# A change to a kernel

A Trainium2 kernel in raw Bass. Each change is traced through the code before it is run; then its result is given, and at the end why.

## The inputs

From the reference program:

~~~python
kernel_name = 'mk_cond_resid_d1_seqx_r4_be2393'
_drawn_inputs = setup_inputs
def setup_inputs(seed: int=0):
    np.random.seed(seed)
    _w = jnp.asarray
    def _rec_inputs():
        import jax
        import jax.numpy as jnp
        _rk = jax.random.key(seed)
        x = -0.000125 + 0.9999 * jax.random.normal(jax.random.fold_in(_rk, 1), (128, 64, 1024), jnp.float32)
        _lenS = 64 - jax.random.randint(jax.random.fold_in(_rk, 7), (128,), 0, max(1, 64 // 4) + 1, jnp.int32)
        _lenS2 = 64 - jax.random.randint(jax.random.fold_in(_rk, 8), (128,), 0, max(1, 64 // 4) + 1, jnp.int32)
        itok_B_6_15 = jax.random.randint(jax.random.fold_in(_rk, 11), (128,), 6, 16, jnp.int32)
        return (x, itok_B_6_15)
    x, itok_B_6_15 = _rec_inputs()
    def _L0_cond_setup():
        import jax, jax.numpy as jnp
        import numpy as np
        B, S, D_IN, D_OUT = (4, 512, 1024, 1024)
        RANK, MAX_LORAS = (16, 32)
        key = jax.random.key(seed)
        ks = jax.random.split(key, 6)
        x = jax.random.normal(ks[0], (B, S, D_IN), dtype=jnp.float32)
        adapter_ids = jax.random.randint(ks[1], (B,), 0, MAX_LORAS)
        base_weight = jax.random.normal(ks[2], (D_OUT, D_IN), dtype=jnp.float32) * D_IN ** (-0.5)
        base_bias = jax.random.normal(ks[3], (D_OUT,), dtype=jnp.float32) * 0.01
        lora_A_w = jax.random.normal(ks[4], (MAX_LORAS, RANK, D_IN), dtype=jnp.float32) * D_IN ** (-0.5)
        lora_B_w = jax.random.normal(ks[5], (MAX_LORAS, D_OUT, RANK), dtype=jnp.float32) * RANK ** (-0.5)
        return {'x': x, 'adapter_ids': adapter_ids, 'base_weight': base_weight, 'base_bias': base_bias, 'lora_A_w': lora_A_w, 'lora_B_w': lora_B_w}
    _L0_cond_all = _L0_cond_setup()
    _L0_cond_in = {k: v for k, v in _L0_cond_all.items() if k in ('base_weight', 'base_bias', 'lora_A_w', 'lora_B_w')}
    del _L0_cond_all
    return {'x': x, 'itok_B_6_15': itok_B_6_15, 'L0_cond_base_weight': _L0_cond_in['base_weight'], 'L0_cond_base_bias': _L0_cond_in['base_bias'], 'L0_cond_lora_A_w': _L0_cond_in['lora_A_w'], 'L0_cond_lora_B_w': _L0_cond_in['lora_B_w']}
def setup_inputs(seed=0):
    import zlib
    import numpy as np
    out = dict(_drawn_inputs(seed))
    spreads = {}
    factors = {'L0_cond_base_bias': 8.0}
    for name, (base, spread) in spreads.items():
        noise = np.random.default_rng([zlib.crc32(name.encode()), seed]).standard_normal(out[name].shape)
        drawn = base * np.exp(spread * noise) if base else spread * noise
        out[name] = jnp.asarray(drawn.astype(out[name].dtype))
    for name, factor in factors.items():
        out[name] = (out[name] * factor).astype(out[name].dtype)
    return out
~~~

## The kernel

This version passes the check below. Lines that stand in the diff are not repeated here, as marked.

~~~python
from contextlib import ExitStack
import concourse.bass as bass
# ... lines 3 to 14 stand in the diff
    NADAPT, R, _ = lora_a.shape
    NQ = P // Q
    DQ = D // NQ
    KT = DQ // Q
# ... lines 19 to 29 stand in the diff
        def sb(name, shape, dt=F32):
            return ctx.enter_context(nc.sbuf_tensor(name, shape, dt))
        def psum(name, shape):
            return ctx.enter_context(nc.psum_tensor(name, shape, F32))
        def sem(name):
# ... lines 35 to 49 stand in the diff
        ident32 = sb("ident32", [P, Q])
        bias_all = sb("bias_all", [P, DOUT])
        result = sb("result", [P, 2, DOUT])
        ids_in = sb("ids_in", [1, NSEQ], I32)
# ... lines 54 to 155 stand in the diff
        @block.gpsimd
# ... lines 157 to 316 stand in the diff
                    b_raw[:, b].rearrange("p s (o r) -> p o s r", r=R),
                ).then_inc(b_is_turned, 1)
            def low_b(t):
                dve.wait_ge(b_high_ready, t + 1)
                nc.vector.tensor_tensor(b_moving[2 * Q:3 * Q, :], b_turned[:, :], b_moving[0:Q, :].bitcast(F32),
# ... lines 322 to 351 stand in the diff
            nc.vector.tensor_scalar(ids_neg[:, :], ids_f[:, :], 0.0, float(NADAPT), ALU.is_lt, ALU.mult).then_inc(ids_step, 1)
            dve.wait_ge(ids_step, 2)
# ... lines 354 to 391 stand in the diff
    import numpy as np
    import concourse.bacc as bacc
    from concourse.bass_utils import run_bass_kernel_spmd
    nc = bacc.Bacc("TRN2", target_bir_lowering=False, num_devices=1)
    arrays, args = {}, []
    for name in _INS:
        a = np.ascontiguousarray(inputs[name])
        arrays[f"in_{name}"] = a
        args.append(nc.dram_tensor(f"in_{name}", a.shape, mybir.dt.from_np(a.dtype), kind="ExternalInput").ap())
    shape = arrays["in_x"].shape
    args.append(nc.dram_tensor("out", shape, F32, kind="ExternalOutput").ap())
    lora_residual(nc, *args)
    ran = run_bass_kernel_spmd(nc, [arrays], core_ids=[0])
    return ran.results[0]["out"]
~~~

## The check

Each version is built for the chip and then run in the instruction-level simulator with its race detector on. The run must end, and the outputs must be finite and agree with the reference within bounds. A version can fail by a data race, a semaphore race, a deadlock, NaN or inf, wrong values, a read of memory that it has not written, or a refusal by the build. The simulator fills memory that was never written with NaN and refuses most reads of bytes that still belong to an earlier tile.

## Change 1, to the kernel above

~~~diff
--- before.py
+++ after.py
@@ -3,12 +3,11 @@
 from concourse import mybir
 P = 128
 Q = 32
-BANK = 512
+GROUP = 256
 ALU = mybir.AluOpType
 F32 = mybir.dt.float32
 F32R = mybir.dt.float32r
 I32 = mybir.dt.int32
-AX_X = mybir.AxisListType.X
 def lora_residual(nc, x, ids, weight, bias, lora_a, lora_b, out):
     NSEQ, S, D = x.shape
     DOUT = weight.shape[0]
@@ -19,11 +18,24 @@
     SPT = P // S
     TILES = NSEQ // SPT
     XB = P // Q
-    ROWS = P + SPT * R
+    NG = DOUT // GROUP
+    PPG = GROUP // P
     NW = DOUT // P
-    NB = DOUT // BANK
     OPT = DOUT // Q
-    assert SPT * R == Q and TILES % 2 == 0 and D == DOUT and OPT == Q
+    SIDE = DOUT - GROUP
+    COLS = DOUT + 2 * Q
+    assert SPT * R == Q and TILES % 2 == 0 and D == DOUT and OPT == Q and NG == 4
+    def at(o):
+        return o if o < SIDE else o + Q
+    A_AT = (SIDE, SIDE + Q + GROUP)
+    PIECES = [
+        [(0, 2 * GROUP, 0, 0), (2 * GROUP, GROUP, 2 * GROUP, 0), (SIDE, GROUP + Q, SIDE, Q)],
+        [(0, 2 * GROUP, 0, 0), (2 * GROUP, GROUP, 2 * GROUP, 0), (SIDE + Q, GROUP + Q, SIDE, 0)],
+    ]
+    H_AT = (0, GROUP)
+    OUT_N = (2 * GROUP, GROUP, GROUP)
+    GROUP_ORDER = [0, NG - 1, 1, 2]
+    PANEL_ORDER = [PPG * g + i for g in GROUP_ORDER for i in range(PPG)]
     x_rows = x.rearrange("n s d -> (n s) d")
     out_rows = out.rearrange("n s d -> (n s) d")
     with ExitStack() as ctx:
@@ -35,15 +47,16 @@
             return ctx.enter_context(nc.semaphore(name))
         w_raw = sb("w_raw", [P, NW, XB, DQ])
         w_turned = sb("w_turned", [P, 2, KT, P])
-        w_high = sb("w_high", [P, KT, DOUT], F32R)
-        w_low = sb("w_low", [P, KT, DOUT], F32R)
-        rows_raw = sb("rows_raw", [P, 2, XB + 1, DQ])
-        turned = sb("turned", [P, KT, ROWS])
-        split = sb("split", [P, 2, 2, KT, ROWS], F32R)
+        w_high = sb("w_high", [P, KT, COLS], F32R)
+        w_low = sb("w_low", [P, KT, COLS], F32R)
+        x_raw = sb("x_raw", [P, 2, XB, DQ])
+        x_turned = sb("x_turned", [P, KT, P])
+        x_split = sb("x_split", [P, 2, 2, KT, P], F32R)
+        a_raw = sb("a_raw", [P, 2, DQ])
+        a_turned = sb("a_turned", [P, KT, Q])
         b_raw = sb("b_raw", [Q, 2, SPT, OPT * R])
         b_turned = sb("b_turned", [Q, DOUT])
         b_moving = sb("b_moving", [P, DOUT], F32R)
-        h_sum = sb("h_sum", [P, Q])
         h_split = sb("h_split", [P, 3, Q], F32R)
         h_stat = sb("h_stat", [P, P], F32R)
         ident = sb("ident", [P, P])
@@ -54,102 +67,116 @@
         ids_f = sb("ids_f", [1, NSEQ])
         ids_neg = sb("ids_neg", [1, NSEQ])
         ids_ok = sb("ids_ok", [1, NSEQ], I32)
-        acc = [[psum(f"acc{b}{n}", [P, BANK]) for n in range(NB)] for b in range(2)]
-        h_acc = [psum(f"h_acc{b}", [P, BANK]) for b in range(2)]
-        h_turned = psum("h_turned", [P, BANK])
+        acc = [[psum(f"acc{b}{n}", [P, 2 * GROUP]) for n in range(3)] for b in range(2)]
+        h_turned = psum("h_turned", [P, 2 * GROUP])
         ids_landed = sem("ids_landed")
         bias_landed = sem("bias_landed")
-        w_landed = [sem(f"w_landed{i}") for i in range(NW)]
-        rows_landed = [sem(f"rows_landed{b}") for b in range(2)]
+        w_landed = [sem(f"w_landed{g}") for g in range(NG)]
+        x_landed = [sem(f"x_landed{b}") for b in range(2)]
+        a_landed = [sem(f"a_landed{b}") for b in range(2)]
         b_landed = [sem(f"b_landed{b}") for b in range(2)]
         stored = [sem(f"stored{b}") for b in range(2)]
         zeroed = sem("zeroed")
+        h_zeroed = sem("h_zeroed")
         ident_ready = sem("ident_ready")
         ids_step = sem("ids_step")
         w_plus_i = sem("w_plus_i")
         w_is_turned = sem("w_is_turned")
         w_high_ready = sem("w_high_ready")
         w_ready = sem("w_ready")
-        rows_turned = sem("rows_turned")
-        high_ready = sem("high_ready")
-        split_ready = sem("split_ready")
-        base_done = sem("base_done")
+        x_is_turned = sem("x_is_turned")
+        x_high_ready = sem("x_high_ready")
+        x_ready = sem("x_ready")
+        a_is_turned = sem("a_is_turned")
+        a_high_ready = sem("a_high_ready")
+        a_ready = sem("a_ready")
+        b_is_turned = sem("b_is_turned")
+        b_high_ready = sem("b_high_ready")
+        b_ready = sem("b_ready")
         h_done = sem("h_done")
-        h_summed = sem("h_summed")
         h_high_ready = sem("h_high_ready")
         h_split_ready = sem("h_split_ready")
         h_is_turned = sem("h_is_turned")
         h_stat_ready = sem("h_stat_ready")
-        b_is_turned = sem("b_is_turned")
-        b_high_ready = sem("b_high_ready")
-        b_ready = sem("b_ready")
+        base_done = sem("base_done")
         lora_done = sem("lora_done")
         result_ready = sem("result_ready")
-        X_DMAS = NQ + NQ * SPT
-        def steps(one_step):
-            def run(eng):
-                with eng.Fori(1, TILES // 2 - 1) as pair:
-                    one_step(2 * pair, 0, pair, True)
-                    one_step(2 * pair + 1, 1, pair, True)
-                one_step(TILES - 2, 0, TILES // 2 - 1, False)
-                one_step(TILES - 1, 1, TILES // 2 - 1, False)
-            return run
+        def from_tile(first, t):
+            return not isinstance(t, int) or t >= first
+        def steps(eng, one_step):
+            with eng.Fori(1, TILES // 2 - 1) as pair:
+                one_step(2 * pair, 0, pair, True, True)
+                one_step(2 * pair + 1, 1, pair, True, True)
+            one_step(TILES - 2, 0, TILES // 2 - 1, False, True)
+            one_step(TILES - 1, 1, TILES // 2 - 1, False, False)
         block = ctx.enter_context(nc.Block())
+        def load_w(eng, g):
+            for q in range(NQ):
+                eng.dma_start(
+                    w_raw[Q * q:Q * q + Q, PPG * g:PPG * g + PPG].rearrange("p i k c -> p (i k) c"),
+                    weight[GROUP * g:GROUP * g + GROUP, DQ * q:DQ * q + DQ].rearrange("(k p) c -> p k c", p=Q),
+                ).then_inc(w_landed[g], 16)
         @block.sync
         def _(sp):
-            def adapter(t, s):
-                return sp.value_load(ids_ok[0:1, bass.ds(SPT * t + s, 1)], min_val=0, max_val=NADAPT - 1)
-            def load_tokens(t, b):
+            def adapters(t):
+                return [sp.value_load(ids_ok[0:1, bass.ds(SPT * t + s, 1)], min_val=0, max_val=NADAPT - 1)
+                        for s in range(SPT)]
+            def load_x(t, b):
+                if from_tile(2, t):
+                    sp.wait_ge(x_is_turned, t - 1)
                 for q in range(NQ):
                     sp.dma_start(
-                        rows_raw[Q * q:Q * q + Q, b, 0:XB, :],
+                        x_raw[Q * q:Q * q + Q, b],
                         x_rows[bass.ds(P * t, P), DQ * q:DQ * q + DQ].rearrange("(k p) c -> p k c", p=Q),
-                    ).then_inc(rows_landed[b], 16)
+                    ).then_inc(x_landed[b], 16)
             def load_a(t, b):
+                chosen = adapters(t)
+                if from_tile(2, t):
+                    sp.wait_ge(a_is_turned, t - 1)
                 for s in range(SPT):
-                    a = adapter(t, s)
                     for q in range(NQ):
                         sp.dma_start(
-                            rows_raw[Q * q + R * s:Q * q + R * s + R, b, XB, :],
-                            lora_a[bass.ds(a, 1), :, DQ * q:DQ * q + DQ].rearrange("a r c -> (a r) c"),
-                        ).then_inc(rows_landed[b], 16)
+                            a_raw[Q * q + R * s:Q * q + R * s + R, b, :],
+                            lora_a[bass.ds(chosen[s], 1), :, DQ * q:DQ * q + DQ].rearrange("a r c -> (a r) c"),
+                        ).then_inc(a_landed[b], 16)
             def load_b(t, b):
-                adapters = [adapter(t, s) for s in range(SPT)]
-                if not isinstance(t, int) or t >= 2:
+                chosen = adapters(t)
+                if from_tile(2, t):
                     sp.wait_ge(b_is_turned, t - 1)
                 for s in range(SPT):
                     sp.dma_start(
                         b_raw[:, b, s, :],
-                        lora_b[bass.ds(adapters[s], 1)].rearrange("a (p o) r -> (a p) (o r)", p=Q),
+                        lora_b[bass.ds(chosen[s], 1)].rearrange("a (p o) r -> (a p) (o r)", p=Q),
                     ).then_inc(b_landed[b], 16)
             def store(t, b):
                 sp.wait_ge(result_ready, t + 1)
                 sp.dma_start(out_rows[bass.ds(P * t, P), :], result[:, b, :]).then_inc(stored[b], 16)
+            load_x(0, 0)
             sp.dma_start(ids_in[:, :], ids.rearrange("(a n) -> a n", a=1)).then_inc(ids_landed, 16)
-            load_tokens(0, 0)
-            load_tokens(1, 1)
+            load_x(1, 1)
             sp.wait_ge(ids_step, 4)
             load_a(0, 0)
             load_a(1, 1)
+            load_w(sp, GROUP_ORDER[2])
+            load_w(sp, GROUP_ORDER[3])
             load_b(0, 0)
             load_b(1, 1)
-            sp.dma_start(bias_all[:, :], bias.rearrange("(a n) -> a n", a=1).partition_broadcast(P)
+            sp.dma_start(bias_all[:, :], bias.rearrange("(a n) -> a n", a=1).to_broadcast([P, DOUT])
                          ).then_inc(bias_landed, 16)
-            for t in range(2):
-                sp.wait_ge(rows_turned, t + 1)
-                load_tokens(t + 2, t)
-                load_a(t + 2, t)
+            load_x(2, 0)
+            load_x(3, 1)
+            load_a(2, 0)
+            load_a(3, 1)
             load_b(2, 0)
             store(0, 0)
-            def step(t, b, pair, full):
-                if full:
-                    sp.wait_ge(rows_turned, t + 1)
-                    load_tokens(t + 2, b)
+            def step(t, b, pair, two_more, one_more):
+                if two_more:
+                    load_x(t + 2, b)
                     load_a(t + 2, b)
-                if full or t == TILES - 2:
+                if one_more:
                     load_b(t + 1, 1 - b)
                 store(t - 1, 1 - b)
-            steps(step)(sp)
+            steps(sp, step)
             store(TILES - 1, 1)
             for b in range(2):
                 sp.wait_ge(stored[b], 16 * (TILES // 2))
@@ -157,160 +184,179 @@
         def _(pool):
             for tile in (ident, ident32):
                 nc.gpsimd.memset(tile[:, :], 0.0).then_inc(zeroed, 1)
+            nc.gpsimd.memset(h_split[:, :, :].bitcast(F32), 0.0).then_inc(h_zeroed, 1)
             pool.wait_ge(zeroed, 2)
-            nc.gpsimd.affine_select(out=ident[:, :], in_=ident[:, :], compare_op=ALU.not_equal, fill=1.0,
-                                    base=0, pattern=[[-1, P]], channel_multiplier=1).then_inc(ident_ready, 1)
             for q in range(NQ):
                 nc.gpsimd.affine_select(out=ident32[:, :], in_=ident32[:, :], compare_op=ALU.not_equal,
                                         fill=1.0, base=-Q * q, pattern=[[-1, Q]],
                                         channel_multiplier=1).then_inc(ident_ready, 1)
-                pool.wait_ge(ident_ready, q + 2)
+                pool.wait_ge(ident_ready, q + 1)
+            nc.gpsimd.affine_select(out=ident[:, :], in_=ident[:, :], compare_op=ALU.not_equal, fill=1.0,
+                                    base=0, pattern=[[-1, P]], channel_multiplier=1).then_inc(ident_ready, 1)
+            for n, i in enumerate(PANEL_ORDER):
+                if n % PPG == 0:
+                    pool.wait_ge(w_landed[i // PPG], 16 * NQ)
+                q, c = P * i // DQ, P * i % DQ
+                for k in range(XB):
+                    diagonal = w_raw[Q * q:Q * q + Q, i, k, c + Q * k:c + Q * k + Q]
+                    nc.gpsimd.tensor_tensor(diagonal, diagonal, ident32[Q * q:Q * q + Q, :],
+                                            ALU.add).then_inc(w_plus_i, 1)
         @block.scalar
         def _(act):
-            def high_rows(t, b):
-                act.wait_ge(rows_turned, t + 1)
-                if not isinstance(t, int) or t >= 2:
+            def high_x(t, b):
+                act.wait_ge(x_is_turned, t + 1)
+                if from_tile(2, t):
                     act.wait_ge(base_done, t - 1)
-                nc.scalar.copy(split[:, b, 0], turned[:, :, :]).then_inc(high_ready, 1)
+                nc.scalar.copy(x_split[:, b, 0], x_turned[:, :, :]).then_inc(x_high_ready, 1)
+            def high_a(t, b):
+                act.wait_ge(a_is_turned, t + 1)
+                if from_tile(2, t):
+                    act.wait_ge(base_done, t - 1)
+                nc.scalar.copy(w_high[:, :, A_AT[b]:A_AT[b] + Q], a_turned[:, :, :]).then_inc(a_high_ready, 1)
             def high_b(t):
                 act.wait_ge(b_is_turned, t + 1)
-                if not isinstance(t, int) or t >= 1:
+                if from_tile(1, t):
                     act.wait_ge(lora_done, t)
                 nc.scalar.copy(b_moving[0:Q, :], b_turned[:, :])
                 nc.scalar.copy(b_moving[Q:2 * Q, :], b_turned[:, :]).then_inc(b_high_ready, 1)
             def copy_h(t):
                 act.wait_ge(h_is_turned, t + 1)
                 nc.scalar.copy(h_stat[0:3 * Q, :], h_turned[0:3 * Q, 0:P]).then_inc(h_stat_ready, 1)
-            def high_w(i):
-                act.wait_ge(w_is_turned, i + 1)
-                nc.scalar.copy(w_high[:, :, P * i:P * i + P], w_turned[:, i % 2]).then_inc(w_high_ready, 1)
-            for i in range(NW):
-                for q in range(NQ):
-                    act.dma_start(
-                        w_raw[Q * q:Q * q + Q, i],
-                        weight[P * i:P * i + P, DQ * q:DQ * q + DQ].rearrange("(k p) c -> p k c", p=Q),
-                    ).then_inc(w_landed[i], 16)
+            def high_w(n):
+                i = PANEL_ORDER[n]
+                act.wait_ge(w_is_turned, n + 1)
+                nc.scalar.copy(w_high[:, :, at(P * i):at(P * i) + P], w_turned[:, n % 2]).then_inc(w_high_ready, 1)
+            load_w(act, GROUP_ORDER[0])
+            load_w(act, GROUP_ORDER[1])
+            high_x(0, 0)
             high_w(0)
-            high_rows(0, 0)
             high_w(1)
-            high_rows(1, 1)
-            for i in range(2, NW):
-                high_w(i)
-                if i == 4:
-                    copy_h(0)
+            high_x(1, 1)
+            high_a(0, 0)
+            high_a(1, 1)
+            for n in range(2, NW):
+                high_w(n)
+            copy_h(0)
             high_b(0)
-            high_rows(2, 0)
+            high_x(2, 0)
+            high_a(2, 0)
             high_b(1)
-            def step(t, b, pair, full):
-                if full or t == TILES - 2:
-                    high_rows(t + 1, 1 - b)
+            def step(t, b, pair, two_more, one_more):
+                if one_more:
+                    high_x(t + 1, 1 - b)
+                    high_a(t + 1, 1 - b)
                 copy_h(t - 1)
                 high_b(t)
-            steps(step)(act)
+            steps(act, step)
             copy_h(TILES - 1)
         @block.tensor
         def _(pe):
-            def h_products(t, b, k):
-                nc.tensor.matmul(h_acc[b][:, 0:2 * Q], split[:, b, 0, k, 0:P], split[:, b, :, k, P:ROWS],
-                                 start=(k == 0), stop=False, skip_group_check=True)
-            def h_products_low(t, b, k):
-                mm = nc.tensor.matmul(h_acc[b][:, 0:Q], split[:, b, 1, k, 0:P], split[:, b, 0, k, P:ROWS],
-                                      start=False, stop=(k == KT - 1), skip_group_check=True)
-                if k == KT - 1:
-                    mm.then_inc(h_done, 1)
+            PASSES = ((0, w_high), (0, w_low), (1, w_high))
             def turn_h(t):
                 pe.wait_ge(h_split_ready, t + 1)
-                nc.tensor.transpose(h_turned[0:3 * Q, 0:P], h_split[:, :, :].bitcast(F32).rearrange("p a c -> p (a c)"),
+                nc.tensor.transpose(h_turned[0:3 * Q, 0:P],
+                                    h_split[:, :, :].bitcast(F32).rearrange("p a c -> p (a c)"),
                                     ident[:, :]).then_inc(h_is_turned, 1)
             def lora(t, b):
                 pe.wait_ge(h_stat_ready, t + 1)
                 pe.wait_ge(b_ready, t + 1)
-                for n in range(NB):
-                    mm = nc.tensor.matmul(acc[b][n][:, :], h_stat[0:3 * Q, :], b_moving[0:3 * Q, BANK * n:BANK * n + BANK],
+                for n, (_, _, first, begin) in enumerate(PIECES[b]):
+                    mm = nc.tensor.matmul(acc[b][n][:, begin:begin + OUT_N[n]], h_stat[0:3 * Q, :],
+                                          b_moving[0:3 * Q, first:first + OUT_N[n]],
                                           start=False, stop=True, skip_group_check=True)
                 mm.then_inc(lora_done, 1)
-            pe.wait_ge(ident_ready, 1)
-            def panel(i, t):
-                n, o = P * i // BANK, P * i % BANK
+            def group(g, t):
+                n = {0: 0, 1: 0, 2: 1, 3: 2}[g]
+                col, width = (PIECES[t][2][0:2] if g == NG - 1 else (GROUP * g, GROUP))
+                begin = GROUP * (g % 2) if n == 0 else 0
                 for k in range(KT):
-                    for lhs, w in ((0, w_high), (0, w_low), (1, w_high)):
-                        mm = nc.tensor.matmul(acc[t][n][:, o:o + P], split[:, t, lhs, k, 0:P],
-                                              w[:, k, P * i:P * i + P],
-                                              start=(o == 0 and k == 0 and lhs == 0 and w is w_high),
+                    for part, w in PASSES:
+                        mm = nc.tensor.matmul(acc[t][n][:, begin:begin + width], x_split[:, t, part, k, :],
+                                              w[:, k, col:col + width],
+                                              start=(begin == 0 and k == 0 and part == 0 and w is w_high),
                                               stop=False, skip_group_check=True)
                 return mm
+            pe.wait_ge(w_ready, PPG)
             for t in range(2):
-                pe.wait_ge(split_ready, t + 1)
-                for k in range(KT):
-                    h_products(t, t, k)
-                    h_products_low(t, t, k)
-            for i in range(NW - 2):
-                pe.wait_ge(w_ready, i + 1)
-                panel(i, 0)
-                panel(i, 1)
-                if i == 2:
-                    turn_h(0)
-            pe.wait_ge(w_ready, NW)
-            panel(NW - 2, 0)
-            panel(NW - 1, 0).then_inc(base_done, 1)
-            panel(NW - 2, 1)
+                pe.wait_ge(x_ready, t + 1)
+                group(GROUP_ORDER[0], t)
+            pe.wait_ge(w_ready, 2 * PPG)
+            for t in range(2):
+                pe.wait_ge(a_ready, t + 1)
+                group(GROUP_ORDER[1], t).then_inc(h_done, 1)
+            pe.wait_ge(w_ready, 3 * PPG)
+            group(GROUP_ORDER[2], 0)
+            group(GROUP_ORDER[2], 1)
+            pe.wait_ge(ident_ready, NQ + 1)
+            turn_h(0)
+            pe.wait_ge(w_ready, 4 * PPG)
+            group(GROUP_ORDER[3], 0).then_inc(base_done, 1)
             lora(0, 0)
-            panel(NW - 1, 1).then_inc(base_done, 1)
-            def step(t, b, pair, full):
-                pe.wait_ge(split_ready, t + 1)
+            group(GROUP_ORDER[3], 1).then_inc(base_done, 1)
+            def step(t, b, pair, two_more, one_more):
+                pe.wait_ge(x_ready, t + 1)
+                pe.wait_ge(a_ready, t + 1)
                 pe.wait_ge(result_ready, t - 1)
                 for k in range(KT):
-                    for n in range(NB):
-                        nc.tensor.matmul(acc[b][n][:, :], split[:, b, 0, k, 0:P], w_high[:, k, BANK * n:BANK * n + BANK],
-                                         start=(k == 0), stop=False, skip_group_check=True)
-                        nc.tensor.matmul(acc[b][n][:, :], split[:, b, 0, k, 0:P], w_low[:, k, BANK * n:BANK * n + BANK],
-                                         start=False, stop=False, skip_group_check=True)
-                    h_products(t, b, k)
-                    h_products_low(t, b, k)
-                    for n in range(NB):
-                        mm = nc.tensor.matmul(acc[b][n][:, :], split[:, b, 1, k, 0:P], w_high[:, k, BANK * n:BANK * n + BANK],
-                                              start=False, stop=False, skip_group_check=True)
+                    for part, w in PASSES:
+                        for n, (col, width, _, _) in enumerate(PIECES[b]):
+                            mm = nc.tensor.matmul(acc[b][n][:, 0:width], x_split[:, b, part, k, :],
+                                                  w[:, k, col:col + width],
+                                                  start=(k == 0 and part == 0 and w is w_high),
+                                                  stop=False, skip_group_check=True)
                     if k == KT - 1:
                         mm.then_inc(base_done, 1)
                     if k == 2:
                         turn_h(t - 1)
                     if k == 4:
                         lora(t - 1, 1 - b)
-            steps(step)(pe)
+            steps(pe, step)
             turn_h(TILES - 1)
             lora(TILES - 1, 1)
         @block.vector
         def _(dve):
-            def turn_rows(t, b, landed):
-                dve.wait_ge(rows_landed[b], 16 * X_DMAS * landed)
-                if not isinstance(t, int) or t >= 1:
-                    dve.wait_ge(high_ready, t)
+            def turn_x(t, b, landed):
+                dve.wait_ge(x_landed[b], 16 * NQ * landed)
+                if from_tile(1, t):
+                    dve.wait_ge(x_high_ready, t)
                 nc.vector.transpose(
-                    turned[:, :, :].rearrange("p j (k c) -> p k j c", c=Q),
-                    rows_raw[:, b].rearrange("p k (j c) -> p k j c", c=Q),
-                ).then_inc(rows_turned, 1)
-            def low_rows(t, b):
-                dve.wait_ge(high_ready, t + 1)
-                nc.vector.tensor_tensor(split[:, b, 1], turned[:, :, :], split[:, b, 0].bitcast(F32),
-                                        ALU.subtract).then_inc(split_ready, 1)
-            def sum_h(t, b):
-                dve.wait_ge(h_done, t + 1)
-                if not isinstance(t, int) or t >= 1:
+                    x_turned[:, :, :].rearrange("p j (k c) -> p k j c", c=Q),
+                    x_raw[:, b].rearrange("p k (j c) -> p k j c", c=Q),
+                ).then_inc(x_is_turned, 1)
+            def low_x(t, b):
+                dve.wait_ge(x_high_ready, t + 1)
+                nc.vector.tensor_tensor(x_split[:, b, 1], x_turned[:, :, :], x_split[:, b, 0].bitcast(F32),
+                                        ALU.subtract).then_inc(x_ready, 1)
+            def turn_a(t, b, landed):
+                dve.wait_ge(a_landed[b], 16 * NQ * SPT * landed)
+                if from_tile(1, t):
+                    dve.wait_ge(a_high_ready, t)
+                nc.vector.transpose(a_turned[:, :, :].rearrange("p j c -> p (j c)"),
+                                    a_raw[:, b, :]).then_inc(a_is_turned, 1)
+            def low_a(t, b):
+                dve.wait_ge(a_high_ready, t + 1)
+                cols = slice(A_AT[b], A_AT[b] + Q)
+                nc.vector.tensor_tensor(w_low[:, :, cols], a_turned[:, :, :], w_high[:, :, cols].bitcast(F32),
+                                        ALU.subtract).then_inc(a_ready, 1)
+            def split_h(t, b):
+                dve.wait_ge(h_done if isinstance(t, int) and t < 2 else base_done, t + 1)
+                if from_tile(1, t):
                     dve.wait_ge(h_is_turned, t)
+                def own(s):
+                    own_h = acc[b][2][S * s:S * s + S, H_AT[b] + R * s:H_AT[b] + R * s + R]
+                    return own_h, h_split[S * s:S * s + S, :, R * s:R * s + R]
                 for s in range(SPT):
-                    nc.vector.tensor_reduce(
-                        h_sum[S * s:S * s + S, R * s:R * s + R],
-                        h_acc[b][S * s:S * s + S, 0:2 * Q].rearrange("p (a c) -> p c a", a=2)[:, R * s:R * s + R, :],
-                        AX_X, ALU.add).then_inc(h_summed, 1)
-                dve.wait_ge(h_summed, SPT * (t + 1))
-                nc.vector.tensor_copy(h_split[:, 0, :], h_sum[:, :])
-                nc.vector.tensor_copy(h_split[:, 2, :], h_sum[:, :]).then_inc(h_high_ready, 1)
-                dve.wait_ge(h_high_ready, t + 1)
-                nc.vector.tensor_tensor(h_split[:, 1, :], h_sum[:, :], h_split[:, 0, :].bitcast(F32),
-                                        ALU.subtract).then_inc(h_split_ready, 1)
+                    own_h, parts = own(s)
+                    for part in (0, 2):
+                        nc.vector.tensor_copy(parts[:, part, :], own_h).then_inc(h_high_ready, 1)
+                dve.wait_ge(h_high_ready, 2 * SPT * (t + 1))
+                for s in range(SPT):
+                    own_h, parts = own(s)
+                    ins = nc.vector.tensor_tensor(parts[:, 1, :], own_h, parts[:, 0, :].bitcast(F32), ALU.subtract)
+                ins.then_inc(h_split_ready, 1)
             def turn_b(t, b, landed):
                 dve.wait_ge(b_landed[b], 16 * SPT * landed)
-                if not isinstance(t, int) or t >= 1:
+                if from_tile(1, t):
                     dve.wait_ge(b_ready, t)
                 nc.vector.transpose(
                     b_turned[:, :].rearrange("p (c o) -> p o c", c=Q),
@@ -322,30 +368,29 @@
                                         ALU.subtract).then_inc(b_ready, 1)
             def finish(t, b, landed):
                 dve.wait_ge(lora_done, t + 1)
-                if not isinstance(t, int) or t >= 2:
+                if from_tile(2, t):
                     dve.wait_ge(stored[b], 16 * landed)
-                for n in range(NB):
-                    ins = nc.vector.tensor_tensor(result[:, b, BANK * n:BANK * n + BANK], acc[b][n][:, :],
-                                                  bias_all[:, BANK * n:BANK * n + BANK], ALU.add)
+                for n, (_, _, first, begin) in enumerate(PIECES[b]):
+                    cols = slice(first, first + OUT_N[n])
+                    ins = nc.vector.tensor_tensor(result[:, b, cols], acc[b][n][:, begin:begin + OUT_N[n]],
+                                                  bias_all[:, cols], ALU.add)
                 ins.then_inc(result_ready, 1)
-            def w_panel(i):
-                dve.wait_ge(w_landed[i], 16 * NQ)
-                q, c = P * i // DQ, P * i % DQ
-                for k in range(XB):
-                    at = w_raw[Q * q:Q * q + Q, i, k, c + Q * k:c + Q * k + Q]
-                    nc.vector.tensor_tensor(at, at, ident32[Q * q:Q * q + Q, :], ALU.add).then_inc(w_plus_i, 1)
-                dve.wait_ge(w_plus_i, XB * (i + 1))
-                if i >= 2:
-                    dve.wait_ge(w_ready, i - 1)
+            def turn_w(n):
+                i = PANEL_ORDER[n]
+                dve.wait_ge(w_plus_i, XB * (n + 1))
+                if n >= 2:
+                    dve.wait_ge(w_ready, n - 1)
                 nc.vector.transpose(
-                    w_turned[:, i % 2].rearrange("p j (k c) -> p k j c", c=Q),
+                    w_turned[:, n % 2].rearrange("p j (k c) -> p k j c", c=Q),
                     w_raw[:, i].rearrange("p k (j c) -> p k j c", c=Q),
                 ).then_inc(w_is_turned, 1)
-            def w_low_panel(i):
-                dve.wait_ge(w_high_ready, i + 1)
-                cols = slice(P * i, P * i + P)
-                nc.vector.tensor_tensor(w_low[:, :, cols], w_turned[:, i % 2], w_high[:, :, cols].bitcast(F32),
+            def low_w(n):
+                i = PANEL_ORDER[n]
+                dve.wait_ge(w_high_ready, n + 1)
+                cols = slice(at(P * i), at(P * i) + P)
+                nc.vector.tensor_tensor(w_low[:, :, cols], w_turned[:, n % 2], w_high[:, :, cols].bitcast(F32),
                                         ALU.subtract).then_inc(w_ready, 1)
+            turn_x(0, 0, 1)
             dve.wait_ge(ids_landed, 16)
             nc.vector.tensor_copy(ids_f[:, :], ids_in[:, :]).then_inc(ids_step, 1)
             dve.wait_ge(ids_step, 1)
@@ -354,38 +399,44 @@
             nc.vector.tensor_tensor(ids_f[:, :], ids_f[:, :], ids_neg[:, :], ALU.add).then_inc(ids_step, 1)
             dve.wait_ge(ids_step, 3)
             nc.vector.tensor_scalar(ids_ok[:, :], ids_f[:, :], 0.0, float(NADAPT - 1), ALU.max, ALU.min).then_inc(ids_step, 1)
-            nc.vector.memset(h_sum[:, :], 0.0)
-            dve.wait_ge(ident_ready, 1 + NQ)
-            w_panel(0)
-            w_low_panel(0)
-            turn_rows(0, 0, 1)
-            low_rows(0, 0)
-            w_panel(1)
-            w_low_panel(1)
-            turn_rows(1, 1, 1)
-            low_rows(1, 1)
-            for i in range(2, NW):
-                w_panel(i)
-                w_low_panel(i)
-                if i == 2:
-                    sum_h(0, 0)
+            low_x(0, 0)
+            turn_w(0)
+            turn_w(1)
+            low_w(0)
+            low_w(1)
+            turn_x(1, 1, 1)
+            turn_a(0, 0, 1)
+            low_x(1, 1)
+            low_a(0, 0)
+            turn_a(1, 1, 1)
+            low_a(1, 1)
+            for n in range(2, NW):
+                turn_w(n)
+                low_w(n)
+            dve.wait_ge(h_zeroed, 1)
+            split_h(0, 0)
             turn_b(0, 0, 1)
             low_b(0)
-            turn_rows(2, 0, 2)
-            low_rows(2, 0)
+            turn_x(2, 0, 2)
+            turn_a(2, 0, 2)
+            low_x(2, 0)
+            low_a(2, 0)
+            dve.wait_ge(bias_landed, 16)
             finish(0, 0, 0)
             turn_b(1, 1, 1)
             low_b(1)
-            def step(t, b, pair, full):
-                sum_h(t - 1, 1 - b)
-                if full or t == TILES - 2:
-                    turn_rows(t + 1, 1 - b, pair + 1 + b)
-                    low_rows(t + 1, 1 - b)
+            def step(t, b, pair, two_more, one_more):
+                split_h(t - 1, 1 - b)
+                if one_more:
+                    turn_x(t + 1, 1 - b, pair + 1 + b)
+                    turn_a(t + 1, 1 - b, pair + 1 + b)
+                    low_x(t + 1, 1 - b)
+                    low_a(t + 1, 1 - b)
                 finish(t - 1, 1 - b, pair - 1 + b)
                 turn_b(t, b, pair + 1)
                 low_b(t)
-            steps(step)(dve)
-            sum_h(TILES - 1, 1)
+            steps(dve, step)
+            split_h(TILES - 1, 1)
             finish(TILES - 1, 1, TILES // 2 - 1)
 _INS = ["x", "itok_B_6_15", "L0_cond_base_weight", "L0_cond_base_bias", "L0_cond_lora_A_w", "L0_cond_lora_B_w"]
 def kernel(**inputs):
~~~

### Trace

1. Hunks in order.
- Constants: `GROUP = 256`, NG=4, PPG=2, SIDE=768, COLS=1088, A_AT=(768,1056), PANEL_ORDER=[0,1,6,7,2,3,4,5]; `at(o)` shifts panels 6, 7 to columns 800..1055.
- Buffers: `w_high`/`w_low` widen; `rows_raw`, `turned` divide into x and a buffers; `split` becomes `x_split`; `h_sum` goes.
- PSUM: `acc` becomes 2×3 banks, `h_acc` goes; new semaphores for x, a and `h_zeroed`.
- Sync: `load_w` by group, separate `load_x`/`load_a`, bias through `to_broadcast`.
- GpSimd: memset of `h_split`, `affine_select` reordered, diagonal add moved here.
- Scalar: `high_x`, `high_a`, `high_w` by order.
- Tensor: `group`, `PIECES`; h comes out of the third bank.
- Vector: `turn_x`, `turn_a`, `low_a`, `split_h`, `turn_w`, `low_w`, a wait on `bias_landed`.

2. Space. KT=8, DQ=256, SPT=2, TILES=64. Per partition in KiB: w_raw 32, w_turned 8, w_high and w_low 34 each, x_raw 8, x_turned 4, x_split 16, a_raw 2, a_turned 1, b_raw 8, b_turned 4, b_moving 4, bias_all 4, result 8, small tiles about 3. The total is near 170, well under the roughly 208 usable. PSUM takes 7 banks of 8. Matmul widths are 512, 256 and 288, each inside one bank.

3. Column layout. For b=0 the third piece reads columns 768..1055: A (32), then weight (256). So h sits at 0, outputs begin at 32, and `H_AT[0]`=0. For b=1 it reads 800..1087: weight, then A, so h sits at 256=`H_AT[1]` and outputs begin at 0. `lora` and `finish` use `begin` and `first`=768 to match. The indices agree.

4. Accumulation flags in the prologue. Bank 0: group 0 starts (begin 0); group 1 at begin 256 has no start. The Trainium skill, "PSUM — Partial Sum Buffer", states that the first matmul clears the bits of the whole bank on the quadrants written, and a later group on disjoint columns overwrites. All 128 partitions are written, so columns 256..511 are overwritten first. Groups 3 and 2 start their own banks. In the loop each of the three pieces starts at k=0. `lora` adds onto columns whose bits are set.

5. GpSimd order. `zeroed` reaches 2, then four `affine_select` on `ident32`, each followed by `wait_ge(ident_ready, q + 1)`; `ident` brings the count to 5, matching `pe.wait_ge(ident_ready, NQ + 1)`. The diagonal add follows the wait for 4 and `w_landed[g] >= 64` (four DMAs, one semaphore per group). Its operands are SBUF, start at partition Q*q together, and the four k slices are disjoint. `turn_w(n)` waits for `w_plus_i >= 4(n+1)`. The memset writes `h_split` through an F32 view, and `dve.wait_ge(h_zeroed, 1)` stands before `split_h(0, 0)`. That write is covered.

6. Prologue progress. DVE `turn_x(0)` needs only the first `load_x`; the id steps then free SP. `turn_w(0)`, `turn_w(1)` need group 0 from ACT's queue; ACT runs `high_x(0)`, `high_w(0)`, `high_w(1)`. `turn_x(1)`, `turn_a(0)`, `low_x(1)`, `low_a(0)`, `turn_a(1)` pair with `high_x(1)`, `high_a(0)`, `high_a(1)` in compatible order. Groups 1 and 2 are issued by SP before any blocking wait beyond `ids_step`. All eight panels finish before `split_h(0)`, `turn_h(0)`, `copy_h(0)`. `high_x(2)` needs `base_done >= 1`, given before `lora(0, 0)`. No cycle appears.

7. PSUM readers. `split_h(0)` reads `acc[0][2]` after `h_done >= 1`; the next PE write to that bank is `lora(0)`, behind `h_stat_ready`, `h_is_turned`, `h_split_ready`. `split_h(1)` has t = 2*pair−1, which is symbolic, so it waits on `base_done >= 2`, later than `h_done` 2. `split_h(63)` is an int ≥ 2 and waits for 64, the final count. PE step t restarts bank b after `result_ready >= t - 1`, that is `finish(t-2)`. `h_high_ready` gains 4 per tile, matching `2 * SPT * (t + 1)`. These accesses are ordered.

8. A columns. `high_a(t)` overwrites `w_high[..A_AT[b]]` after `base_done >= t - 1`, the last reader being tile t−2; the other buffer's piece does not include those columns. `low_a` follows through `a_high_ready`. PE waits on `a_ready >= t + 1`. The reuse is closed by that `base_done` wait.

9. Loads. `load_x(t)` waits `x_is_turned >= t - 1`, `load_a(t)` waits `a_is_turned >= t - 1`, so one batch per buffer is in flight. `turn_x(t+1)` with landed = pair+1+b: tile 3 needs 2 batches, tile 4 needs 3, tile 63 needs 32; the counts fit.

10. Reuse of `x_turned` and `a_turned` on DVE. Does the transpose for tile t overwrite while `low_x(t-1)` or `low_a(t-1)` still reads? `turn_x(t)` waits only `x_high_ready >= t`, which covers ACT's read. In the prologue `turn_a(1, 1, 1)` directly follows `low_a(0, 0)` with only `a_high_ready >= 1`, already met; no wait on `a_ready`. This is write after read on one queue. The Trainium skill, "PSUM — Partial Sum Buffer", gives VectorE's queue as strict FIFO; the hazard reported in "VectorE: DVE Perf Modes" is read after write, where a reader sees the writer's tail stale. Here the earlier instruction consumes its input stream before the later one, entering the same in-order pipe behind it, emits output, so the write cannot overtake the read. Every read after write on DVE in the change carries a wait (`h_high_ready`, or one through ACT).

11. The `h_split` rewrite. `split_h(t)` waits `h_is_turned >= t`, which follows `h_split_ready` of tile t−1, covering PE's read. Only the diagonal blocks are written, at partitions 0 and 64; the rest stay zero from the memset. The subtract has one PSUM input and one SBUF input, which is legal.

12. Steady loop, t=2. DVE: `split_h(1)`, `turn_x(3)`, `turn_a(3)`, `low_x(3)` needs `high_x(3)`, which needs `base_done >= 2`, given in the prologue. PE reaches `turn_h(1)`, ACT `copy_h(1)`, then `lora(1)` needs `b_ready >= 2` from the prologue; `finish(1)` follows. At t=3 `high_x(4)` needs `base_done >= 3` from PE step 2, whose `lora(1)` depends on nothing later. SP's `load_x(t+2)` needs `turn_x(t)`, done a step earlier. The tail t=62, 63 follows the same counts.

13. Remaining points. `to_broadcast([P, DOUT])` is a repeating DMA source, which the hardware allows; the builder's handling of the call is not printed. `h_stat` reuse: `copy_h(t)` follows `turn_h(t)`, issued on PE after `lora(t-1)`, and matmuls complete in program order. The h product keeps three passes, so precision holds.

14. Weighing. No certain fault was found. The riskiest new access is `high_a` writing into `w_high` while PE streams neighbouring columns, closed by `act.wait_ge(base_done, t - 1)` and the disjoint pieces; next is the back-to-back `low_a`/`turn_a` of step 10, resting on queue order. Residual risk lies in a build refusal for the F32-view memset or the broadcast call. The forecast is a pass.

Verdict before the run: it passes the check (chance of passing: 66 in 100).

### Result

The version failed with a data race.

~~~text
RaceCondition: Serialization hazard (Pool instruction with Q7 core 6 reading SBUF partitions 96-111 then Pool instruction with Q7 core 0 reading SBUF partitions 96-111): the earlier instruction is Pool instruction #13 and engine Pool is only synchronized with Pool instructions through #12 when the current instruction issues; two Q7 cores both reading, or both writing, the same 16 SBUF partitions at the same time can corrupt data and hang the Pool engine (seen on trn2 hardware). Make the Pool engine wait for the earlier instruction's completion before it issues the current one.
Earlier instruction:
I-752 :  PL TensorScalarAffineSelect out=[dt.float32@ident_set:[[128, 128], [1, 128]]] in=[R[Pool_val_1065353216_753], dt.float32@ident_set:[[128, 128], [1, 128]]] base=0 pattern=[[-1, 128]] channel_multiplier=1 compare_op=AluOpType.not_equal fill_value=nan  update:S[ident_ready]++1
Current instruction:
I-765 :  PL TensorTensor wait:S[w_landed3]>=64 out=[dt.float32@w_raw_set+792576:[[8192, 32], [1, 32]]] in=[dt.float32@w_raw_set+792576:[[8192, 32], [1, 32]], dt.float32@ident32_set+3072:[[32, 32], [1, 32]]] op=AluOpType.add  update:S[w_plus_i]++1
~~~

## Trying a fix

The message pairs the `affine_select` on `ident`, Pool instruction #13, with the first diagonal `tensor_tensor` that waits for `w_landed3`. `PANEL_ORDER` runs 0, 1, 6, 7; panel 6 has q = 768 // 256 = 3, so its operands start at partition 96 and Q7 core 0 serves 96-111. The select starts at partition 0, so core 6 serves 96-111. The change put this select after the last `pool.wait_ge(ident_ready, q + 1)`, whose count of 4 covers the Pool only through #12; the wait on `w_landed` says nothing of it. A repair can make the Pool wait for the fifth increment before the diagonal adds. One wait before the loop serves all panels; the adds themselves meet any given partitions from one core only, as each q keeps its start.

~~~diff
--- before.py
+++ after.py
@@ -194,4 +194,5 @@
             nc.gpsimd.affine_select(out=ident[:, :], in_=ident[:, :], compare_op=ALU.not_equal, fill=1.0,
                                     base=0, pattern=[[-1, P]], channel_multiplier=1).then_inc(ident_ready, 1)
+            pool.wait_ge(ident_ready, NQ + 1)
             for n, i in enumerate(PANEL_ORDER):
                 if n % PPG == 0:
~~~

Five selects increment `ident_ready`, all issued before the new wait, so the count of 5 is reached and no cycle arises. It completes the full-width select and everything before it, the `h_split` memset included, before core 0 touches partitions 96-111. Buffers and later counts are unchanged. The remaining risk is a second fault hidden behind the first, in the DVE reuse of `a_turned` or the new PSUM layout; the recounted waits there hold, so a pass is likelier. Chance of passing: 85 in 100.

The patched version failed with a data race.

~~~text
RaceCondition: Single-core race (core 0)
WRITE(a_turned) without proper synchronization with prior op READ(a_turned) which is DVE instruction #14, but this WRITE is only synchronized with DVE instructions through #12.
Prior Instruction I-1490 : DVE TensorTensor wait:S[a_high_ready]>=1 out=[dt.float32r@w_low_set+768:[[8704, 128], [1088, 8], [1, 32]]] in=[dt.float32@a_turned_set:[[256, 128], [1, 256]], dt.float32@w_high_set+768:[[8704, 128], [1088, 8], [1, 32]]] op=AluOpType.subtract  update:S[a_ready]++1
Current Instruction I-1493 : DVE StreamTranspose wait:S[a_high_ready]>=1 out=[dt.float32@a_turned_set:[[256, 128], [1, 256]]] in=[dt.float32@a_raw_set+256:[[512, 128], [1, 256]]]  update:S[a_is_turned]++1
~~~

### A second try, on top of the first

The run shows the first fault is gone; one that it hid now shows. DVE instruction #14 is `low_a(0, 0)`, which reads `a_turned`; the current one is the transpose of `turn_a(1, 1, 1)`, which rewrites it, synchronized only through #12. Its wait `a_high_ready >= 1` follows ACT's copy, and #14 waited for that same count, so it says nothing of #14's completion. Step 10 saw the pair and let queue order stand for that wait. `low_a(t-1)` brings `a_ready` to t, so `turn_a` must wait for t; that holds at every call, loop included. `turn_x` has the same gap: `x_high_ready` covers ACT's read of `x_turned`, not that of `low_x`. Its present call order supplies later waits by the way, so the same mend there makes the reuse explicit.

~~~diff
--- before.py
+++ after.py
@@ -321,4 +321,5 @@
                 if from_tile(1, t):
                     dve.wait_ge(x_high_ready, t)
+                    dve.wait_ge(x_ready, t)
                 nc.vector.transpose(
                     x_turned[:, :, :].rearrange("p j (k c) -> p k j c", c=Q),
@@ -333,4 +334,5 @@
                 if from_tile(1, t):
                     dve.wait_ge(a_high_ready, t)
+                    dve.wait_ge(a_ready, t)
                 nc.vector.transpose(a_turned[:, :, :].rearrange("p j c -> p (j c)"),
                                     a_raw[:, b, :]).then_inc(a_is_turned, 1)
~~~

`low_a(t-1)` and `low_x(t-1)` stand earlier on DVE than the waits for their counts, in the prologue and in every step, so neither can block, and each closes the reuse of its buffer. `turn_b` already waits for `b_ready` and `turn_w` for `w_ready`; `h_split` is guarded through `h_is_turned`. No buffer changes. A third fault deeper in the loop, in the shared columns of `w_high` or in `acc`, is the risk left; the recounted orders hold. Chance of passing: 87 in 100.

The patched version passed the check.

The passing run confirms that both reported races are gone from the patched version, which was not run on a chip. The patch cures them by completion waits and keeps every part of the change. The `x_ready` wait was not tested alone, and by the second try's own account it adds no needed order. Against the first try's "the recounted waits there hold": for `a_turned` the wait `a_high_ready >= 1` did not cover `low_a(0, 0)`.

## Why change 1 failed

Two rules decide the case. The first is the first message's: two Q7 cores must not both read, or both write, the same 16 SBUF partitions at once. Before the change the diagonal add ran on VectorE behind `dve.wait_ge(ident_ready, 1 + NQ)`, so no Pool add followed the select.

The second is the race detector's: an instruction that rewrites a buffer must be ordered after the completion of its last reader, even when both are on one engine. Between two compute instructions, a wait met by another engine's earlier copy, or a place in the same queue, does not give that. In the earlier kernel `turned` held x and A rows together, and `w_panel(1)` and `w_low_panel(1)`, with their waits, stood between `low_rows(0, 0)` and `turn_rows(1, 1, 1)`. The change left nothing between `low_a(0, 0)` and `turn_a(1, 1, 1)`.

The first message reports possible corruption and a hang of the Pool engine, seen on trn2. The Trainium skill, "GPSIMD Engine Reference", confirms that consecutive Pool instructions are no barrier between cores.

The trace in hindsight. Step 5 went wrong. It says "The diagonal add follows the wait for 4 and `w_landed[g] >= 64`", then argues from disjoint slices. It noted that `ident` brings `ident_ready` to 5 but matched that count to PE's wait alone, never asking whether Pool itself waits for 5. It also never computed q per panel: 0, 0, 3, 3, 1, 1, 2, 2. The printed code shows a 128-partition instruction left in flight, then 32-partition instructions with shifting start partitions, on an engine whose cores are not ordered between instructions. That was grounds to suspect a race.

Step 10 found the second pair, and even that `a_ready` was not waited for, but concluded that "the write cannot overtake the read". The second message refuses that reasoning: queue order is not completion. Step 14 listed that pair as resting on queue order, yet named only a build refusal as residual risk and listed no Pool access as a race. The counts in steps 2 to 4, 7 and 9 recount correctly.

To carry over. When instructions are moved onto GpSimd, list the partition range of each one and of the Pool instructions still in flight before it. Where the start partition changes over shared partitions, look for a Pool wait on the earlier instruction's completion, even if the two touch different tensors. When a scratch buffer is rewritten by a compute instruction on the engine that last read it, look for a wait that follows that read's completion; queue order does not stand in for it.
